# A change to a kernel

A Trainium2 kernel in raw Bass. Each change is traced through the code before it is run; then its result is given, and at the end why.

## The inputs

From the reference program:

~~~python
kernel_name = 'mk_gnn_preln_d2_gnn_r32_f0a046'
~~~

The reference program's inputs, by name, type and shape:

~~~text
x: float32 [3125, 128]
src: int32 [53125]
dst: int32 [53125]
L0_gnn_enc_w1: float32 [128, 128]
L0_gnn_enc_b1: float32 [128]
L0_gnn_enc_w2: float32 [128, 128]
L0_gnn_enc_b2: float32 [128]
L0_gnn_conv_w: float32 [5, 128, 128]
L0_gnn_gru_wih: float32 [384, 128]
L0_gnn_gru_whh: float32 [384, 128]
L0_gnn_gru_bih: float32 [384]
L0_gnn_gru_bhh: float32 [384]
L0_gnn_dec_w1: float32 [128, 128]
L0_gnn_dec_b1: float32 [128]
L0_gnn_dec_w2: float32 [128, 128]
L0_gnn_dec_b2: float32 [128]
L1_gnn_W1: float32 [256, 128]
L1_gnn_b1: float32 [256]
L1_gnn_W2: float32 [128, 256]
L1_gnn_b2: float32 [128]
~~~

## The kernel

This version passes the check below. Parts that the changes do not touch are left out, as marked.

~~~python
import concourse.bass as bass
from concourse import mybir
from contextlib import ExitStack
def gnn_kernel(nc, x, src, dst, edges, row_ends, enc_w1T, enc_b1, enc_w2T, enc_b2, conv_wT, gru_wihT, gru_whhT,
               gru_bih, gru_bhh, dec_w1T, dec_b1, dec_w2T, dec_b2, l1_w1T, l1_b1, l1_w2T, l1_b2, out):
    F32, F16, BF16, I32 = mybir.dt.float32, mybir.dt.float16, mybir.dt.bfloat16, mybir.dt.int32
    FP8 = mybir.dt.float8e3
    ALU, ACT, AX = mybir.AluOpType, mybir.ActivationFunctionType, mybir.AxisListType
    N, F = x.shape
    E = src.shape[0]
    L = conv_wT.shape[0]
    G = 3 * F
    HID = l1_w1T.shape[1]
    P = 128
    GP = 125
# ... lines 16 to 18 left out
    FT = N // P
    LR = N - FT * P
    rows = lambda t: min(P, N - t * P)
    NG = (N + 2 * P - 1) // (2 * P)
    FG = N // (2 * P)
    TL = 2 * NG
# ... lines 25 to 29 left out
    KW = 5
    PW = 128
    NW = N // W
# ... lines 33 to 40 left out
    J = 16
    GW = J // 2
    NBT = (NW + J - 1) // J
# ... lines 44 to 49 left out
    LIMIT = 1000.0
    TC = 4
    CH = [(t, min(TC, T - t)) for t in range(0, T, TC)]
    NC = len(CH)
    width = lambda c: min(TC * P, N - TC * P * c)
# ... lines 55 to 57 left out
    NORMS = [(c, c + 1) for c in range(NC)]
    S0 = 64.0
# ... lines 60 to 63 left out
    with ctx:
        def sb(name, shape, dt):
            return ctx.enter_context(nc.sbuf_tensor(name, shape, dt))
        def sem(name):
            return ctx.enter_context(nc.semaphore(name))
# ... lines 69 to 79 left out
        AT = sb("AT", [128, T * DP + 256 * NG - DP], FP8)
        CT = sb("CT", [128, NG * SC * 2], FP8)
        HT = sb("HT", [128, N], F32)
        H16 = sb("H16", [128, 2, TL, 2, F], F16)
# ... lines 84 to 91 left out
        ident = sb("ident", [128, 128], F32)
# ... lines 93 to 99 left out
        aggS = sb("aggS", [128, TC * P], F32)
# ... lines 101 to 113 left out
        mv = sb("mv", [128, TL, 2], F32)
        lnsc = sb("lnsc", [128, TL], F32)
        chk = sb("chk", [128, 4], F32)
        flag_f = sb("flag_f", [1, 5], F32)
        flag = sb("flag", [1, 1], I32)
        mhalf = sb("mhalf", [128, 1], F32)
        lnb = sb("lnb", [128, TL], F32)
        X32 = H16[:, 1, :, :, :].rearrange("p t h f -> p (t h f)").bitcast(F32).rearrange("p (t f) -> p t f", t=TL)
        S16 = yS[:, :].bitcast(F16).rearrange("p (h n) -> p h n", h=2)
        (B_R, B_Z, B_HN, B_IN, B_E1, B_E2, B_D1, B_L1) = range(8)
        PSA = ctx.enter_context(nc.psum_tensor("PSA", [128, 8, 512], F32))
        PS = [PSA[:, i, :] for i in range(8)]
# ... lines 126 to 140 left out
        wtop = early([GP, KW * PW], F32)
# ... lines 142 to 176 left out
        onesL = late([128, 128], F32)
        dinvB = late([128, N], F32)
        U32 = HT[:, 0:2 * FG * F].rearrange("p (t f) -> p t f", f=F)
        U32L = nS[:, 0:2 * F].rearrange("p (t f) -> p t f", f=F)
# ... lines 181 to 186 stand in the diff
        V16 = H16[:, 0, :, :, :]
        Z16 = late([P, TL, 2 * F], F16).rearrange("p t (h f) -> p t h f", h=2)
# ... lines 189 to 207 left out
        AGG, RB, ZB, NB, IB, TB, CB = (0, 1), 2, 3, 4, 5, 6, 7
        AHEAD = 4
# ... lines 210 to 226 stand in the diff
        steps_set = sem("steps_set"); window_starts = sem("window_starts")
        compares_ready = sem("compares_ready"); samples_counted = sem("samples_counted")
        rows_found = sem("rows_found")
# ... lines 230 to 233 left out
        window_bank_free = sem("window_bank_free")
        ident_set = sem("ident_set"); gate_biases = sem("gate_biases")
        mhalf_set = sem("mhalf_set"); weights_loaded = sem("weights_loaded"); combined_loaded = sem("combined_loaded"); encoder_loaded = sem("encoder_loaded")
# ... lines 237 to 246 stand in the diff
        sum_ready = sem("sum_ready"); sum_copied = sem("sum_copied"); hidden_product = sem("hidden_product")
        reset_product = sem("reset_product"); update_product = sem("update_product")
        input_product = sem("input_product"); reset_gate = sem("reset_gate"); update_gate = sem("update_gate")
        new_gate = sem("new_gate"); reset_hidden = sem("reset_hidden"); new_input = sem("new_input")
# ... lines 251 to 257 stand in the diff
        scales_turned = sem("scales_turned"); scales_stored = sem("scales_stored"); scales_broadcast = sem("scales_broadcast")
        state_moved = [sem(f"state_moved{c}") for c in range(NC)]
        dec1_product = sem("dec1_product"); dec1_relu = sem("dec1_relu"); dec2_product = sem("dec2_product")
        dec2_biased = sem("dec2_biased"); sigmoid_ready = sem("sigmoid_ready")
        input2_ready = sem("input2_ready"); input2_hi = sem("input2_hi"); input2_hi_early = sem("input2_hi_early"); input2_lo = sem("input2_lo")
        sum1_ready = sem("sum1_ready"); sum1_scaled = sem("sum1_scaled"); expand_product = sem("expand_product")
# ... lines 264 to 268 left out
        check_ready = sem("check_ready"); check_summed = sem("check_summed"); flag_ready = sem("flag_ready")
# ... lines 270 to 291 left out
        def general_vector(dve):
            n = [0]
            def link(ins):
                n[0] += 1
                ins.then_inc(general_chain, 1)
                dve.wait_ge(general_chain, n[0])
# ... lines 298 to 305 left out
            def edges(first, to, frm, fi, ti):
                with dve.Fori(0, T) as k:
                    dve.wait_ge(gedges_loaded, (first + k + 1) * 32)
                    dve.sem_inc(general_tick, 1)
                    with dve.Fori(0, EC) as i:
# ... lines 311 to 313 left out
                        else:
                            b = dve.value_load(ebuf[0:1, fi, bass.ds(i, 1)], min_val=0, max_val=N - 1)
                            ins = nc.vector.tensor_tensor(to[:, bass.ds(a, 1)], to[:, bass.ds(a, 1)],
# ... lines 317 to 445 left out
        def general_scalar(act):
            def normalized(k):
                act.wait_ge(gnorm_ready, k + 1)
                if k:
                    act.wait_ge(gnormal_transposed, NC)
                for t in range(T):
                    nc.scalar.activation(gU[:, t, :], gX[:, t, :], ACT.Relu, bias=lnb[0:GP, t:t + 1],
                                         scale=lnsc[0:GP, t:t + 1]).then_inc(gtile_normalized, 1)
                for c, (t0, nt) in enumerate(CH):
                    act.wait_ge(gnormal_transposed, k * NC + c + 1)
                    nc.scalar.activation(gB[:, t0 * GP:(t0 + nt) * GP], PS[TB][:, 0:nt * GP], ACT.Copy).then_inc(gnormal_copied, 1)
# ... lines 457 to 489 left out
        def _(sp):
# ... lines 491 to 495 left out
            sp.dma_start(X32[:, 0:t1, :], x_tiles[:, 0:t1, :]).then_inc(x_loaded[0], 16)
            sp.wait_ge(edges_gathered[0], 16)
            sp.dma_start(X32[:, t1:FT, :], x_tiles[:, t1:FT, :]).then_inc(x_loaded[1], 16)
            for p0, p1 in ((0, LR // 16 * 16), (LR // 16 * 16, LR)):
                sp.dma_start(X32[p0:p1, FT, :], x[FT * P + p0:FT * P + p1, :]).then_inc(x_loaded[1], 16)
            for d, v in ((convT, conv_wT.rearrange("l k m -> k l m")), (wih, gru_wihT)):
                sp.dma_start(d, v).then_inc(combined_loaded, 16)
            for d, v in ((whh[:, :], gru_whhT),
# ... lines 504 to 509 stand in the diff
            for l in range(2):
                sp.dma_start(comb[:, l, :], comb_dram[l, :, :]).then_inc(comb_loaded[l], 16)
            sp.wait_ge(window_bank_free, NGR)
            def columns(t):
                n = P if t < FT else 64
                sp.dma_start_transpose(out=CTP[:, :, t * P:t * P + n],
                                       in_=AT[0:n, t * DP:t * DP + 256 * NG].bitcast(BF16)).then_inc(columns_moved, 16)
            order = [FT] + list(range(FT))
            for t in order[0:5]:
                columns(t)
            for l in range(L - 1):
                for c in range(NC):
# ... lines 522 to 533 left out
                    if l == 0 and c == 5:
                        sp.wait_ge(sum_ready, NC)
                        for p0, p1 in ((0, LR // 16 * 16), (LR // 16 * 16, LR)):
                            sp.dma_start(AT3[64 + p0:64 + p1, FT, :], AT3[p0:p1, FT, :]).then_inc(tail_doubled, 16)
# ... lines 538 to 612 left out
        def _(pool):
# ... lines 614 to 626 left out
            pool.iota(wstart1, [[W * PW, KW]], base=-1, channel_multiplier=W,
                      allow_small_or_imprecise_dtypes=True).then_inc(window_starts, 1)
            pool.iota(iotaP, [[1, 128], [0, 2]], base=0, channel_multiplier=0,
                      allow_small_or_imprecise_dtypes=True).then_inc(onehot_iotas, 1)
            pool.memset(mv[:, :, :], 1.0).then_inc(small_set, 1)
            def gathered(k):
                pool.wait_ge(rows_found, k + 1)
# ... lines 634 to 636 left out
            def roots(n):
                t0, t1 = CH[NORMS[n][0]][0], CH[NORMS[n][1] - 1][0] + CH[NORMS[n][1] - 1][1]
                pool.wait_ge(variances_ready, n + 1)
                pool.tensor_tensor(lnsc[0:P, t0:t1], mv[0:P, t0:t1, 1], mhalf[:, 0:1].to_broadcast([P, t1 - t0]), ALU.pow
                                   ).then_inc(roots_ready, 1)
# ... lines 642 to 651 left out
            pool.memset(deg[:, :], 0.0).then_inc(small_set, 1)
            pool.memset(tail16[:, :], 0.0).then_inc(small_set, 1)
            pool.memset(VP[:, :], 0.0).then_inc(packs_cleared, 1)
# ... lines 655 to 661 stand in the diff
            pool.wait_ge(diag_set, 2)
            pool.affine_select(out=diag[:, :, :], in_=diag[:, :, :], compare_op=ALU.not_equal, fill=1.0,
                               base=0, pattern=[[-1, 2 * P], [1, 2]], channel_multiplier=2).then_inc(diag_set, 1)
            pool.wait_ge(variances_ready, len(NORMS) + 1)
            pool.tensor_tensor(dinv[0:P, :], deg[0:P, :], mhalf[:, 0:1].to_broadcast([P, T]), ALU.pow).then_inc(roots_ready, 1)
            def low_half(c):
                pool.wait_ge(input2_hi_early, c + 1) if c < EARLY else pool.wait_ge(input2_hi, c + 1 - EARLY)
                for u0, nu, k in parts(c):
                    last = pool.tensor_tensor(V16[0:k, u0:u0 + nu, 1, :], hidden2(k, u0, nu),
# ... lines 671 to 682 stand in the diff
                    low_half(c)
            pool.wait_ge(flag_ready, 1)
            with pool.If(pool.value_load(flag[0:1, 0:1], min_val=0, max_val=1000) > 0):
                for k in range(2):
                    pool.wait_ge(gvariances_ready, k + 1)
                    pool.tensor_tensor(lnsc[0:GP, 0:T], mv[0:GP, 0:T, 1], mhalf[0:GP, :].to_broadcast([GP, T]), ALU.pow).then_inc(groots_ready, 1)
# ... lines 689 to 691 left out
        def _(dve):
            n = [0]
            def link(ins):
                n[0] += 1
                ins.then_inc(vector_chain, 1)
                dve.wait_ge(vector_chain, n[0])
            dve.wait_ge(row_ends_loaded, 16)
            link(nc.vector.tensor_scalar(ends, ends_i, -1.0, TOP, ALU.mult, ALU.add))
            dve.wait_ge(window_starts, 1)
            for w0, w1 in ((0, PW), (PW, KW * PW)):
                link(nc.vector.tensor_scalar(full[:, w0:w1], wtop[:, w0:w1], ends[0:GP, 1:2], None, ALU.is_lt))
                nc.vector.scalar_tensor_tensor(part[:, w0:w1], wtop[:, w0:w1], ends[0:GP, 0:1], full[:, w0:w1],
                                               ALU.is_lt, ALU.subtract).then_inc(compares_ready, 1)
            dve.wait_ge(window_starts, 4)
# ... lines 706 to 720 left out
            def first_norm(n):
                c0, c1 = NORMS[n]
# ... lines 723 to 726 left out
                nc.vector.tensor_scalar(mv[0:P, t0:t1, 1], mv[0:P, t0:t1, 1], 1e-5, None, ALU.add).then_inc(variances_ready, 1)
            def keys(k):
# ... lines 729 to 737 left out
                nc.vector.scalar_tensor_tensor(k_, k_, float(W), t_, ALU.is_le, ALU.mult).then_inc(keys_ready, 1)
# ... lines 739 to 748 left out
            def shifts(s):
                t0, nt = CH[s]
# ... lines 751 to 763 stand in the diff
            shifts(0)
            first_norm(1)
            dve.wait_ge(onehot_iotas, 1)
            for b in range(NBT):
# ... lines 768 to 780 stand in the diff
                    j = u0 - CU[c][0]
                    y = yS[0:k, j * F:(j + nu) * F].rearrange("p (t f) -> p t f", t=nu)
                    last = nc.vector.tensor_tensor(y, PS[CB][0:k, j * F:(j + nu) * F].rearrange("p (t f) -> p t f", t=nu),
                                                   dec2b[0:k, :].unsqueeze(1).to_broadcast([k, nu, F]), ALU.add)
# ... lines 785 to 798 left out
            def norm_scales(c):
                t0, nt = CU[c]
                dve.wait_ge(roots_ready, len(NORMS) + 1 + c + 1)
                sc = lnsc[0:P, t0:t0 + nt]
                link(nc.vector.scalar_tensor_tensor(sc, dinvU[0:P, t0:t0 + nt], S1, sc, ALU.mult, ALU.mult))
                nc.vector.scalar_tensor_tensor(lnb[0:P, t0:t0 + nt], mv[0:P, t0:t0 + nt, 0], -1.0, sc,
                                               ALU.mult, ALU.mult).then_inc(scales2_ready, 1)
            def degrees():
                dve.wait_ge(degree_summed, T)
                link(nc.vector.tensor_reduce(chk[0:P, 0:1], deg[0:P, :], AX.X, ALU.add))
                nc.vector.tensor_scalar(deg[0:P, :], deg[0:P, :], 1.0, 1.0, ALU.add, ALU.max).then_inc(variances_ready, 1)
# ... lines 810 to 851 left out
            def decoded_tail():
                for c in range(NC + 2):
                    if c < NC:
                        n0, w = CH[c][0] * P, width(c)
# ... lines 856 to 859 left out
                        nc.vector.scalar_tensor_tensor(aggS[:, 0:w], PS[SUM1[c % 3]][:, 0:w], 1.0 / S1,
                                                       dinvB[:, n0:n0 + w], ALU.mult, ALU.mult).then_inc(sum1_scaled, 1)
                    if c >= 2:
                        t0, nt = CU[c - 2]
                        dve.wait_ge(projected_hi, c - 1)
                        for j in range(nt):
                            k = rows2(t0 + j)
                            last = nc.vector.scalar_tensor_tensor(
                                Z16[0:k, t0 + j, 1, :], PS[IB][0:k, j * F:j * F + F], dinvs[0:k, t0 + j:t0 + j + 1],
                                Z16[0:k, t0 + j, 0, :], ALU.mult, ALU.subtract)
# ... lines 870 to 883 stand in the diff
                    link(nc.vector.scalar_tensor_tensor(OUT[:, u, :], bank[:, 0:F], dinvO[:, u:u + 1], X32[:, u, :],
# ... lines 885 to 890 stand in the diff
                            k = rows2(2 * FG + j)
                            last = nc.vector.scalar_tensor_tensor(
                                OUT[0:k, 2 * FG + j, :], PS[IB][0:k, j * F:j * F + F], dinvU[0:k, 2 * FG + j:2 * FG + j + 1],
                                X32[0:k, 2 * FG + j, :], ALU.mult, ALU.add)
                        last.then_inc(last_output_ready, 1)
            dve.wait_ge(weights_loaded, 8 * 16)
            nc.vector.tensor_tensor(bias[:, 0:2], bias[:, 9:11], bias[:, 12:14], ALU.add)
# ... lines 898 to 900 left out
            dve.wait_ge(encoded_lo, NC)
            link(nc.vector.tensor_reduce(chk[:, 1:2], HT[:, :], AX.X, ALU.max, apply_absolute_value=True))
            link(nc.vector.tensor_scalar(chk[:, 1:2], chk[:, 1:2], LIMIT, None, ALU.is_gt))
            def new_gate_input(q, c):
# ... lines 905 to 907 left out
                nc.vector.scalar_tensor_tensor(rS[:, 0:w], PS[NB][:, 0:w], bias[:, B_HN:B_HN + 1],
                                               rS[:, 0:w], ALU.add, ALU.mult).then_inc(reset_hidden, 1)
                dve.wait_ge(reset_hidden, q + 1)
                dve.wait_ge(input_product, q + 1)
                nc.vector.tensor_tensor(rS[:, 0:w], PS[IB][:, 0:w], rS[:, 0:w], ALU.add).then_inc(new_input, 1)
            def new_state(q, c):
                n0, w = CH[c][0] * P, width(c)
# ... lines 915 to 923 left out
            def state_low(q, c):
                n0, w = CH[c][0] * P, width(c)
# ... lines 926 to 974 left out
            dve.wait_ge(flag_ready, 1)
            with dve.If(dve.value_load(flag[0:1, 0:1], min_val=0, max_val=1000) > 0):
# ... lines 977 to 982 stand in the diff
                pe.wait_ge(compares_ready, 1 if k == 0 else 2)
                nc.tensor.matmul(PS[k][0:PW, 0:NS + 1], part[:, k * PW:(k + 1) * PW], samp,
                                 start=True, stop=True).then_inc(samples_counted, 1)
            def transposed_keys(k):
                if k == 0:
                    pe.wait_ge(ident_set, 2)
                else:
                    pe.wait_ge(state_encoded, (3, 6, NC, NC)[k - 1])
# ... lines 991 to 1006 left out
            def combine(l):
                pe.wait_ge(combined_loaded, 2 * 16)
                pe.wait_ge(comb_copied, l) if l else pe.wait_ge(rows_found, 1)
                nc.tensor.matmul(PS[0][:, 0:G], convT[:, l, :], wih, start=True, stop=True).then_inc(comb_product, 1)
            def encoder(off):
# ... lines 1012 to 1018 stand in the diff
                    for j in range(nt):
                        last = nc.tensor.transpose(PS[EA][:, j * P:j * P + k], X32[0:k, t0 + j, :], ident[0:k, 0:k])
                    last.then_inc(x_transposed, 1)
                if off % 2 == 0 and s >= 1:
                    w1 = width(s - 1)
                    pe.wait_ge(enc1_relu, s)
                    if s >= 2:
                        pe.wait_ge(state_encoded, s - 1)
                    pe.wait_ge(keys_copied, 1 + sum(k < off + ENC for k in KEYS_AT))
                    nc.tensor.matmul(PS[EC2][:, 0:w1], enc2, rS[:, 0:w1], start=True, stop=True).then_inc(enc2_product, 1)
                if off % 2 == 1 and s < NC:
                    pe.wait_ge(x_copied, s + 1)
# ... lines 1031 to 1046 stand in the diff
                        between(t // TC)
                    if ready is not None and t % TC == 0:
                        pe.wait_ge(*ready(t // TC))
                    for h in range(2 if t < FT or l == 0 else 1):
                        last = nc.tensor.matmul(bank[:, 0:w], H16[:, l % 2, t, h, :], AT3[:, t, n0:n0 + w],
# ... lines 1052 to 1054 left out
            def gates(l, q, c):
                n0, w = CH[c][0] * P, width(c)
# ... lines 1057 to 1069 left out
                nc.tensor.matmul(PS[RB][:, 0:w], cl[:, 0:F], aggS[:, 0:w], start=False, stop=True).then_inc(reset_product, 1)
                nc.tensor.matmul(PS[ZB][:, 0:w], cl[:, F:2 * F], aggS[:, 0:w], start=False, stop=True).then_inc(update_product, 1)
                pe.wait_ge(new_input, q) if q else None
                nc.tensor.matmul(PS[IB][:, 0:w], cl[:, 2 * F:G], aggS[:, 0:w], start=True, stop=True).then_inc(input_product, 1)
            def decode1(c):
                n0, w = CH[c][0] * P, width(c)
# ... lines 1076 to 1078 left out
                nc.tensor.matmul(PS[TB][:, 0:w], dec1[:, :], HT[:, n0:n0 + w], start=True, stop=True).then_inc(dec1_product, 1)
# ... lines 1080 to 1090 left out
            def permute_scales():
                pe.wait_ge(roots_ready, len(NORMS) + 1)
# ... lines 1093 to 1095 left out
                nc.tensor.transpose(PS[CB][0:T, 2 * T:2 * T + 128], dinv[:, :], ident[:, :]).then_inc(scales_permuted, 1)
            def last_chunks(l):
                def step(g):
                    if g == 2:
                        gates(l, (l + 1) * NC - 1, NC - 1)
                    if g == NC - 1 and l == 0:
# ... lines 1102 to 1108 stand in the diff
                    pe.wait_ge(window_bank_free, filled(n0 + w))
# ... lines 1110 to 1118 stand in the diff
                    pe.wait_ge(sum_copied, 1)
                for t in range(t0, t0 + nt):
                    for h in range(2):
                        last = nc.tensor.matmul(agg_bank(q)[:, 0:w], H16[:, 0, t, h, :], AT3[:, t, n0:n0 + w],
# ... lines 1123 to 1137 left out
            for l in range(L):
                for c in range(NC):
# ... lines 1140 to 1143 left out
                    if AHEAD < q:
                        n0, w = CH[c][0] * P, width(c)
# ... lines 1146 to 1162 left out
            def expand(c):
                w = width(c)
                pe.wait_ge(sum1_scaled, c + 1)
                if c == 0:
                    pe.wait_ge(weights2_loaded, 48)
                    pe.wait_ge(update_gate, L * NC)
                else:
                    pe.wait_ge(expand_relu, 2 * c)
                for k in range(HID // F):
                    nc.tensor.matmul(PS[RB + k][:, 0:w], w1[:, k * F:(k + 1) * F], aggS[:, 0:w],
                                     start=True, stop=True).then_inc(expand_product, 1)
            def project(c):
                u0, nu = CU[c]
                pe.wait_ge(expand_relu, 2 * (c + 1))
                if c >= 1:
                    pe.wait_ge(projected_lo, c)
                for u in range(u0, u0 + nu):
                    j = u - u0
                    for k in range(HID // F):
                        last = nc.tensor.matmul(PS[IB][0:rows2(u), j * F:(j + 1) * F],
                                                (rS, zS)[k][:, nodes(u, TC * P * c)], w2[:, k, :],
                                                start=(k == 0), stop=(k == 1))
                last.then_inc(project_product, 1)
            def partial_sum(bank, c, halves, g, ready=None):
                n0, w = CH[c][0] * P, width(c)
                if ready is not None:
                    pe.wait_ge(ready, g + 1)
                for u in range(TC * g, TC * g + TC):
                    for h in range(2):
                        nc.tensor.matmul(PS[bank][:, 0:w], halves[:, u, h, :], CT2[:, u // 2, n0:n0 + w, u % 2],
                                         start=(u == 0 and h == 0), stop=False)
            def last_pairs_sum(bank, c, tile, done):
                n0, w = CH[c][0] * P, width(c)
                nc.tensor.matmul(PS[bank][:, 0:w], tile[:, :], CTL[:, n0:n0 + w], start=False, stop=True).then_inc(done, 1)
            pe.wait_ge(sum_copied, L * NC - 1)
            pe.wait_ge(columns_moved, 16 * T)
# ... lines 1199 to 1207 stand in the diff
            partial_sum(SUM1[1], 1, V16, 0)
            decode2(NC - 2)
            partial_sum(SUM1[1], 1, V16, 1)
            decode1(NC - 1)
# ... lines 1212 to 1228 stand in the diff
            partial_sum(SUM1[2], 2, V16, 5)
            last_pairs_sum(SUM1[2], 2, VP, sum1_ready)
            expand(1)
            project(0)
            for c in range(3, NC):
                pe.wait_ge(sum1_scaled, c - 2)
# ... lines 1235 to 1239 left out
            def tile_sum(u, s0, s1):
                for s in range(s0, s1):
                    nc.tensor.matmul(PS[TILES[u % STARTED]][:, 0:2 * F], CT2[:, s // 2, nodes(u), s % 2],
                                     Z16[:, s, :, :].rearrange("p h f -> p (h f)"), start=(s == 0), stop=False)
            def tile_ends(u):
                nc.tensor.matmul(PS[TILES[u % STARTED]][:, 0:F], CTL[:, nodes(u)], ZP[:, :], start=False, stop=True
                                 ).then_inc(sum2_ready, 1)
# ... lines 1247 to 1270 stand in the diff
            for u in range(STARTED, 2 * FG):
# ... lines 1272 to 1277 stand in the diff
                        for h in range(2):
                            nc.tensor.matmul(PS[ZB][:, 0:w], Z16[:, s, h, :], CT2[:, s // 2, n0:n0 + w, s % 2],
                                             start=(s == 0 and h == 0), stop=False)
                    nc.tensor.matmul(PS[ZB][:, 0:w], ZP[:, :], CTL[:, n0:n0 + w], start=False, stop=True).then_inc(last_summed, 1)
                if u == STARTED + 1:
# ... lines 1283 to 1287 left out
            pe.wait_ge(flag_ready, 1)
# ... lines 1289 to 1291 left out
        def _(act):
# ... lines 1293 to 1298 left out
            def decode_hidden(c):
                n0, w = CH[c][0] * P, width(c)
# ... lines 1301 to 1320 left out
            def second_input(c):
                t0, nt = CU[c]
                act.wait_ge(scales2_ready, c + 1)
                for t in range(t0, t0 + nt):
                    k = rows2(t)
                    nc.scalar.activation(hidden2(k, t, 1)[:, 0, :], X32[0:k, t, :], ACT.Relu, bias=lnb[0:k, t:t + 1],
                                         scale=lnsc[0:k, t:t + 1]).then_inc(input2_ready, 1)
# ... lines 1328 to 1341 left out
            def normalized(s):
                t0, nt = CH[s]
                act.wait_ge(shifts_ready, s + 1)
                for t in range(t0, t0 + nt):
                    k = rows(t)
                    last = nc.scalar.activation(X32[0:k, t, :], X32[0:k, t, :], ACT.Relu, bias=lnb[0:k, t:t + 1],
                                                scale=lnsc[0:k, t:t + 1])
                last.then_inc(tile_normalized, 1)
            def encoder(off):
# ... lines 1351 to 1360 left out
                if off % 2 == 0 and s >= 1:
                    n0, w = CH[s - 1][0] * P, width(s - 1)
                    act.wait_ge(enc2_product, s)
                    nc.scalar.activation(HT[:, n0:n0 + w], PS[EC2][:, 0:w], ACT.Identity, bias=bias[:, B_E2:B_E2 + 1]
                                         ).then_inc(state_encoded, 1)
                if off % 2 == 0 and s < NC:
                    w = width(s)
# ... lines 1368 to 1383 stand in the diff
                if q >= 1:
                    act.wait_ge(input_product, q)
                nc.scalar.activation(aggS[:, 0:w], agg_bank(q)[:, 0:w], ACT.Copy, scale=1.0 / S0).then_inc(sum_copied, 1)
            def sigmoids(q, c):
                w = width(c)
# ... lines 1389 to 1391 left out
                nc.scalar.activation(rS[:, 0:w], PS[RB][:, 0:w], ACT.Sigmoid, bias=bias[:, B_R:B_R + 1]).then_inc(reset_gate, 1)
# ... lines 1393 to 1406 left out
            nc.scalar.activation(samp[:, 0:NS], samp_i[:, :, 0], ACT.Copy, bias=TOP, scale=-1.0).then_inc(samples_converted, 1)
            copied_keys(0)
            normalized(0)
# ... lines 1410 to 1417 stand in the diff
                    encoder(b - ENC)
                if b in COMB:
                    act.wait_ge(comb_product, COMB.index(b) + 1)
                    nc.scalar.activation(combS[:, COMB.index(b), :], PS[0][:, 0:G], ACT.Copy).then_inc(comb_copied, 1)
                if b == max(t for t in PART if PART[t][0] == 0) + 1:
# ... lines 1423 to 1426 left out
            for l in range(L):
                for c in range(NC + 2 if l < L - 1 else NC):
# ... lines 1429 to 1440 left out
                    if l == L - 1 and c == NC - 1:
                        decode_hidden(c - 2)
# ... lines 1443 to 1448 stand in the diff
                            act.wait_ge(state_moved[c - 3], 32 * (l + 1))
                        elif c == 2 and l >= 1:
                            act.wait_ge(state_moved[NC - 2], 32 * l)
                        nc.scalar.activation(S16[:, 0, 0:wb] if c - 2 < NC - 1 else tail16[:, 0:LR], HT[:, n0:n0 + wb],
                                             ACT.Copy, scale=S0).then_inc(state_hi, 1)
# ... lines 1454 to 1477 left out
            for c in range(1, NC + 2):
# ... lines 1479 to 1486 left out
                if c >= 2:
# ... lines 1488 to 1490 left out
                    for j in range(nt):
                        k = rows2(t0 + j)
                        last = nc.scalar.activation(Z16[0:k, t0 + j, 0, :], PS[IB][0:k, j * F:j * F + F], ACT.Copy,
                                                    scale=dinvs[0:k, t0 + j:t0 + j + 1])
# ... lines 1495 to 1538 left out
~~~

## The check

Each version is built for the chip and then run in the instruction-level simulator with its race detector on. The run must end, and the outputs must be finite and agree with the reference within bounds. A version can fail by a data race, a semaphore race, a deadlock, NaN or inf, wrong values, a read of memory that it has not written, or a refusal by the build. The simulator fills memory that was never written with NaN and refuses most reads of bytes that still belong to an earlier tile.

## Change 1, to the kernel above

~~~diff
--- before.py
+++ after.py
@@ -181,6 +181,7 @@
         hidden2 = lambda k, u0, nu: U32[0:k, u0:u0 + nu, :] if u0 < 2 * FG else U32L[0:k, u0 - 2 * FG:u0 - 2 * FG + nu, :]
         SUM1, TILES = (1, 0, 6), (0, 7, 4, 1, 6)
         STARTED = len(TILES)
+        CHECKED = 4
         EARLY = 3
         OUT = late([P, TL, F], F32)
         dinvO = late([P, TL], F32)
@@ -210,17 +211,17 @@
         ENC = -1
         KEYS_AT = {5: 1, 11: 2, 17: 3, 23: 4}
         assert all(b + 1 < k * (PW // J) for b, k in KEYS_AT.items())
-        PART = {7: (0, 0), 8: (0, 1), 9: (0, 2), 14: (1, 0), 16: (1, 1)}
-        PART.update({5 + 2 * g: (0, g) for g in range(3, NC)})
-        PART.update({16 + g: (1, g) for g in range(2, NC)})
-        PART.update({23 + g: (2, g) for g in range(NC)})
-        PART.update({30 + g: (3, g) for g in range(NC)})
-        PART.update({37 + g: (4, g) for g in range(NBT - 37)})
-        BEGUN = NBT - 37
+        PART = {7: (0, 0), 8: (0, 1), 15: (1, 0), 17: (1, 1)}
+        PART.update({6 + 2 * g: (0, g) for g in range(2, NC)})
+        PART.update({17 + g: (1, g) for g in range(2, NC)})
+        PART.update({24 + g: (2, g) for g in range(NC)})
+        PART.update({31 + g: (3, g) for g in range(NC)})
+        PART.update({38 + g: (4, g) for g in range(NBT - 38)})
+        BEGUN = NBT - 38
         COMB = [2 + l for l in range(L)]
         assert max(PART) < NBT and len(PART) == AHEAD * NC + BEGUN
         EA, EB, EC2 = 6, 1, 7
-        agg_bank = lambda q: PS[(0, TB, 1, CB)[q] if q < AHEAD else AGG[q % 2]]
+        agg_bank = lambda q: PS[(0, 1, TB, CB)[q] if q < AHEAD else AGG[q % 2]]
         filled = lambda w: 2 * ((w + J * W - 1) // (J * W))
         samples_loaded = sem("samples_loaded")
         row_ends_loaded = sem("row_ends_loaded"); samples_converted = sem("samples_converted")
@@ -237,10 +238,10 @@
         weights2_loaded = sem("weights2_loaded"); x_loaded = [sem("x_loaded0"), sem("x_loaded1")]; x_reloaded = sem("x_reloaded")
         late_ones_set = sem("late_ones_set")
         variances_ready = sem("variances_ready"); roots_ready = sem("roots_ready")
-        shifts_ready = sem("shifts_ready"); tile_normalized = sem("tile_normalized"); scales2_ready = sem("scales2_ready")
+        shifts_ready = sem("shifts_ready"); tile_normalized = sem("tile_normalized"); later_normalized = sem("later_normalized"); scales2_ready = sem("scales2_ready")
         x_transposed = sem("x_transposed"); x_copied = sem("x_copied"); enc1_product = sem("enc1_product")
         enc1_relu = sem("enc1_relu"); enc2_product = sem("enc2_product"); state_encoded = sem("state_encoded")
-        encoded_transposed = sem("encoded_transposed")
+        encoded_moved = sem("encoded_moved")
         encoded_hi = sem("encoded_hi"); encoded_lo = sem("encoded_lo")
         comb_product = sem("comb_product"); comb_copied = sem("comb_copied"); comb_stored = sem("comb_stored")
         comb_loaded = [sem("comb_loaded0"), sem("comb_loaded1")]
@@ -251,7 +252,7 @@
         state_ready = sem("state_ready"); state_hi = sem("state_hi")
         state_lo = sem("state_lo")
         degree_summed = sem("degree_summed"); small_set = sem("small_set")
-        tail_doubled = sem("tail_doubled"); tail_cleared = sem("tail_cleared"); columns_moved = sem("columns_moved")
+        tail_doubled = sem("tail_doubled"); columns_moved = sem("columns_moved")
         scales_permuted = sem("scales_permuted"); scales_spread = sem("scales_spread")
         diag_set = sem("diag_set"); loops_added = sem("loops_added"); last_pairs_packed = sem("last_pairs_packed")
         packs_cleared = sem("packs_cleared"); input2_packed = sem("input2_packed"); projected_packed = sem("projected_packed")
@@ -504,6 +505,12 @@
                          (bias[:, 6:7], dec_b1), (bias[:, 7:9], l1_b1), (bias[:, 9:12], gru_bih), (bias[:, 12:15], gru_bhh),
                          (dec1[:, :], dec_w1T), (dec2[:, :], dec_w2T), (dec2b[:, :], dec_b2.to_broadcast([128, F]))):
                 sp.dma_start(d, v).then_inc(weights_loaded, 16)
+            for c, (t0, nt) in enumerate(CH):
+                w = nt * P
+                sp.wait_ge(encoded_hi, c + 1)
+                sp.dma_start_transpose(out=H16[:, 0, t0:t0 + nt, 0, :], in_=S16[:, 0, 0:w]).then_inc(encoded_moved, 16)
+                sp.wait_ge(encoded_lo, c + 1)
+                sp.dma_start_transpose(out=H16[:, 0, t0:t0 + nt, 1, :], in_=S16[:, 1, 0:w]).then_inc(encoded_moved, 16)
             sp.wait_ge(comb_copied, L)
             sp.dma_start(comb_dram.rearrange("l k m -> k l m"), combS).then_inc(comb_stored, 16)
             sp.wait_ge(comb_stored, 16)
@@ -655,7 +662,6 @@
             pool.memset(ZP[:, :], 0.0).then_inc(packs_cleared, 1)
             pool.memset(AT[:, T * DP:T * DP + 256 * NG - DP], 0.0).then_inc(small_set, 1)
             pool.memset(AT3[:, :, N:DP], 0.0).then_inc(small_set, 1)
-            pool.memset(H16[:, 0, FT, :, :], 0.0).then_inc(tail_cleared, 1)
             pool.wait_ge(input_product, (L - 1) * NC)
             pool.memset(over[:, :], 0.0).then_inc(diag_set, 1)
             pool.memset(diag[:, :, :], 0.0).then_inc(diag_set, 1)
@@ -671,12 +677,14 @@
                                               V16[0:k, u0:u0 + nu, 0, :], ALU.subtract)
                 last.then_inc(input2_lo, 1)
             for c, (t0, nt) in enumerate(CU):
+                if c == 3:
+                    for c1 in range(EARLY):
+                        low_half(c1)
                 pool.wait_ge(variances_ready, len(NORMS) + 2 + c)
                 pool.tensor_tensor(lnsc[0:P, t0:t0 + nt], mv[0:P, t0:t0 + nt, 1], mhalf[:, 0:1].to_broadcast([P, nt]), ALU.pow
                                    ).then_inc(roots_ready, 1)
                 if c == 3:
-                    for c1 in range(4):
-                        low_half(c1)
+                    low_half(c)
                     pool.memset(Z16[:, TL - 2:TL, :, :], 0.0).then_inc(late_ones_set, 1)
                     pool.memset(onesL, 1.0).then_inc(late_ones_set, 1)
                 if c >= 4:
@@ -751,13 +759,21 @@
                 dve.wait_ge(roots_ready, s + 1)
                 nc.vector.scalar_tensor_tensor(lnb[:, t0:t0 + nt], mv[:, t0:t0 + nt, 0], -1.0, lnsc[:, t0:t0 + nt],
                                                ALU.mult, ALU.mult).then_inc(shifts_ready, 1)
+            def normalized(s):
+                t0, nt = CH[s]
+                dve.wait_ge(roots_ready, s + 1)
+                for t in range(t0, t0 + nt):
+                    k = rows(t)
+                    last = nc.vector.tensor_scalar(X32[0:k, t, :], X32[0:k, t, :], mv[0:k, t, 0:1], lnsc[0:k, t:t + 1],
+                                                   ALU.subtract, ALU.mult)
+                last.then_inc(later_normalized, 1)
             def low_encoded(s):
-                t0, nt = CH[s]
-                k = rows(t0)
+                n0, w = CH[s][0] * P, width(s)
                 dve.wait_ge(encoded_hi, s + 1)
-                nc.vector.scalar_tensor_tensor(
-                    H16[0:k, 0, t0:t0 + nt, 1, :], PS[EB][0:k, 0:nt * F].rearrange("p (t f) -> p t f", t=nt), S0,
-                    H16[0:k, 0, t0:t0 + nt, 0, :], ALU.mult, ALU.subtract).then_inc(encoded_lo, 1)
+                if s >= 1:
+                    dve.wait_ge(encoded_moved, 32 * s)
+                nc.vector.scalar_tensor_tensor(S16[:, 1, 0:w], HT[:, n0:n0 + w], S0, S16[:, 0, 0:w], ALU.mult, ALU.subtract
+                                               ).then_inc(encoded_lo, 1)
             dve.wait_ge(small_set, 1)
             first_norm(0)
             keys(0)
@@ -768,13 +784,15 @@
                 onehots(b)
                 if b in KEYS_AT:
                     keys(KEYS_AT[b])
+                if b == 0:
+                    shifts(1)
                 if b % 2 == 1 and (b + 3) // 2 < NC:
                     first_norm((b + 3) // 2)
-                if b % 2 == 0 and b // 2 + 1 < NC:
-                    shifts(b // 2 + 1)
+                if b % 2 == 0 and 2 <= b // 2 + 1 < NC:
+                    normalized(b // 2 + 1)
                 off = b - ENC
-                if off >= 5 and off % 2 == 1 and (off - 5) // 2 < NC:
-                    low_encoded((off - 5) // 2)
+                if off >= 4 and off % 2 == 0 and (off - 4) // 2 < NC:
+                    low_encoded((off - 4) // 2)
             def decoder_bias(c):
                 dve.wait_ge(dec2_product, c + 1)
                 for u0, nu, k in parts(c):
@@ -870,14 +888,6 @@
                         last.then_inc(projected_lo, 1)
                     if c < NC:
                         biased_output(c)
-                link(nc.vector.tensor_reduce(chk[0:P, 2:3], Z16[:, :, 0, :], AX.XY, ALU.max, apply_absolute_value=True))
-                nc.vector.tensor_scalar(chk[0:P, 2:3], chk[0:P, 2:3], LIMIT * S0, None, ALU.is_gt).then_inc(check_ready, 1)
-                dve.wait_ge(check_summed, 1)
-                nc.vector.tensor_scalar(flag_f[:, 0:1], PS[RB][0:1, 0:1], float(E), None, ALU.not_equal)
-                nc.vector.tensor_copy(flag_f[:, 1:2], PS[RB][0:1, 1:2])
-                link(nc.vector.tensor_copy(flag_f[:, 2:4], PS[RB][0:1, 2:4]))
-                link(nc.vector.tensor_reduce(flag_f[:, 4:5], flag_f[:, 0:4], AX.X, ALU.add))
-                nc.vector.tensor_copy(flag[:, :], flag_f[:, 4:5]).then_inc(flag_ready, 1)
                 for u in range(2 * FG):
                     bank = PS[TILES[u % STARTED]]
                     dve.wait_ge(sum2_ready, u + 1)
@@ -885,6 +895,16 @@
                                                         ALU.mult, ALU.add))
                     nc.vector.scalar_tensor_tensor(OUT[:, u, :], bank[:, F:2 * F], dinvO[:, u:u + 1], OUT[:, u, :],
                                                    ALU.mult, ALU.add).then_inc(output_ready, 1)
+                    if u == CHECKED:
+                        link(nc.vector.tensor_reduce(chk[0:P, 2:3], Z16[:, :, 0, :], AX.XY, ALU.max, apply_absolute_value=True))
+                        nc.vector.tensor_scalar(chk[0:P, 2:3], chk[0:P, 2:3], LIMIT * S0, None, ALU.is_gt).then_inc(check_ready, 1)
+                    if u == FG + CHECKED:
+                        dve.wait_ge(check_summed, 1)
+                        nc.vector.tensor_scalar(flag_f[:, 0:1], PS[RB][0:1, 0:1], float(E), None, ALU.not_equal)
+                        nc.vector.tensor_copy(flag_f[:, 1:2], PS[RB][0:1, 1:2])
+                        link(nc.vector.tensor_copy(flag_f[:, 2:4], PS[RB][0:1, 2:4]))
+                        link(nc.vector.tensor_reduce(flag_f[:, 4:5], flag_f[:, 0:4], AX.X, ALU.add))
+                        nc.vector.tensor_copy(flag[:, :], flag_f[:, 4:5]).then_inc(flag_ready, 1)
                     if u == FG - 1:
                         dve.wait_ge(sum2_transposed, 1)
                         for j in range(2):
@@ -977,6 +997,9 @@
                 general_vector(dve)
         @block.tensor
         def _(pe):
+            pe.wait_ge(window_starts, 1)
+            for _ in range(2):
+                nc.tensor.matmul(PS[EA][:, :], wtop[:, 0:128], wtop[:, 0:512], start=True, stop=True)
             pe.wait_ge(window_starts, 4)
             pe.wait_ge(samples_converted, 1)
             for k in range(KW):
@@ -1012,7 +1035,7 @@
                 s, w = off // 2, width(min(off // 2, NC - 1))
                 if off % 2 == 0 and s < NC:
                     t0, nt = CH[s]
-                    pe.wait_ge(tile_normalized, s + 1)
+                    pe.wait_ge(tile_normalized, s + 1) if s < 2 else pe.wait_ge(later_normalized, s - 1)
                     if s >= 1:
                         pe.wait_ge(enc1_relu, s)
                     k = rows(t0)
@@ -1031,16 +1054,6 @@
                     if s == 0:
                         pe.wait_ge(encoder_loaded, 4 * 16)
                     nc.tensor.matmul(PS[EA][:, 0:w], enc1, aggS[:, 0:w], start=True, stop=True).then_inc(enc1_product, 1)
-                if off % 2 == 1 and s >= 1:
-                    t0, nt = CH[s - 1]
-                    pe.wait_ge(state_encoded, s)
-                    if s >= 2:
-                        pe.wait_ge(encoded_lo, s - 1)
-                    k = rows(t0)
-                    for j in range(nt):
-                        last = nc.tensor.transpose(PS[EB][0:k, j * F:(j + 1) * F],
-                                                   HT[:, (t0 + j) * P:(t0 + j) * P + k], ident[:, :])
-                    last.then_inc(encoded_transposed, 1)
             def aggregate(bank, w, n0, l, ready=None, between=None):
                 for t in range(T):
                     if between is not None and t % TC == 0:
@@ -1102,7 +1115,7 @@
                         pe.wait_ge(tail_doubled, 32)
                 return step
             def aggregate_part(q, g):
-                pe.wait_ge(encoded_lo, g + 1)
+                pe.wait_ge(encoded_moved, 32 * (g + 1))
                 t0, nt = CH[g]
                 n0, w = CH[q][0] * P, width(q)
                 if g == 0:
@@ -1110,9 +1123,9 @@
                 if g == 0 and q == 0:
                     pe.wait_ge(comb_copied, L)
                 if g == 0 and q == 1:
+                    pe.wait_ge(rows_found, 2)
+                if g == 0 and q == 2:
                     pe.wait_ge(enc1_relu, NC)
-                if g == 0 and q == 2:
-                    pe.wait_ge(encoded_lo, NC)
                 if g == 0 and q == 3:
                     pe.wait_ge(keys_copied, KW)
                 if g == 0 and q == 4:
@@ -1199,9 +1212,9 @@
             pe.wait_ge(loops_added, NG)
             partial_sum(SUM1[0], 0, V16, 0, input2_lo)
             partial_sum(SUM1[0], 0, V16, 1, input2_lo)
+            partial_sum(SUM1[0], 0, V16, 2, input2_lo)
             decode2(NC - 3)
             gates(L - 1, L * NC - 1, NC - 1)
-            partial_sum(SUM1[0], 0, V16, 2, input2_lo)
             partial_sum(SUM1[0], 0, V16, 3, input2_lo)
             decode1(NC - 2)
             pe.wait_ge(sum_copied, L * NC)
@@ -1212,17 +1225,18 @@
             partial_sum(SUM1[1], 1, V16, 2)
             decode2(NC - 1)
             partial_sum(SUM1[1], 1, V16, 3)
-            for g in (4, 5):
-                partial_sum(SUM1[0], 0, V16, g, input2_lo)
-                partial_sum(SUM1[1], 1, V16, g)
+            partial_sum(SUM1[0], 0, V16, 4, input2_lo)
+            partial_sum(SUM1[1], 1, V16, 4)
             pe.wait_ge(dec1_relu, NC)
             partial_sum(SUM1[2], 2, V16, 0)
+            partial_sum(SUM1[0], 0, V16, 5, input2_lo)
+            partial_sum(SUM1[1], 1, V16, 5)
             partial_sum(SUM1[2], 2, V16, 1)
+            partial_sum(SUM1[2], 2, V16, 2)
             pe.wait_ge(input2_packed, 64)
             pe.wait_ge(last_pairs_packed, 4 * NC)
             last_pairs_sum(SUM1[0], 0, VP, sum1_ready)
             last_pairs_sum(SUM1[1], 1, VP, sum1_ready)
-            partial_sum(SUM1[2], 2, V16, 2)
             partial_sum(SUM1[2], 2, V16, 3)
             expand(0)
             partial_sum(SUM1[2], 2, V16, 4)
@@ -1247,24 +1261,20 @@
             pe.wait_ge(sum1_scaled, 5)
             pe.wait_ge(projected_lo, 4)
             tile_sum(0, 0, 16)
+            expand(NC - 1)
             pe.wait_ge(dec2_biased, NC)
             tile_sum(1, 0, 16)
-            expand(NC - 1)
+            project(NC - 2)
             tile_sum(2, 0, 16)
-            project(NC - 2)
-            pe.wait_ge(sum1_scaled, NC)
             tile_sum(3, 0, 16)
+            project(NC - 1)
             tile_sum(4, 0, 16)
-            project(NC - 1)
             pe.wait_ge(projected_lo, 5)
             for u in range(STARTED):
                 tile_sum(u, 16, 20)
             pe.wait_ge(projected_lo, 6)
             for u in range(STARTED):
                 tile_sum(u, 20, 24)
-            pe.wait_ge(late_ones_set, 2)
-            pe.wait_ge(check_ready, 1)
-            nc.tensor.matmul(PS[RB][0:1, 0:4], onesL[:, 0:1], chk[:, 0:4], start=True, stop=True).then_inc(check_summed, 1)
             pe.wait_ge(projected_packed, 64)
             for u in range(STARTED):
                 tile_ends(u)
@@ -1272,6 +1282,10 @@
                 pe.wait_ge(output_ready, u - STARTED + 1)
                 tile_sum(u, 0, 24)
                 tile_ends(u)
+                if u == CHECKED + STARTED:
+                    pe.wait_ge(late_ones_set, 2)
+                    pe.wait_ge(check_ready, 1)
+                    nc.tensor.matmul(PS[RB][0:1, 0:4], onesL[:, 0:1], chk[:, 0:4], start=True, stop=True).then_inc(check_summed, 1)
                 if u == STARTED:
                     n0, w = CH[NC - 1][0] * P, width(NC - 1)
                     for s in range(0, 24):
@@ -1368,16 +1382,13 @@
                     act.wait_ge(x_transposed, s + 1)
                     if s >= 1:
                         act.wait_ge(enc1_product, s)
-                    nc.scalar.activation(aggS[:, 0:w], PS[EA][:, 0:w], ACT.Copy).then_inc(x_copied, 1)
+                    nc.scalar.activation(aggS[:, 0:w], PS[EA][:, 0:w], ACT.Relu).then_inc(x_copied, 1)
                 if off % 2 == 1 and s >= 1:
-                    t0, nt = CH[s - 1]
-                    k = rows(t0)
-                    act.wait_ge(encoded_transposed, s)
-                    if s == NC:
-                        act.wait_ge(tail_cleared, 1)
-                    nc.scalar.activation(H16[0:k, 0, t0:t0 + nt, 0, :],
-                                         PS[EB][0:k, 0:nt * F].rearrange("p (t f) -> p t f", t=nt),
-                                         ACT.Copy, scale=S0).then_inc(encoded_hi, 1)
+                    n0, w = CH[s - 1][0] * P, width(s - 1)
+                    act.wait_ge(state_encoded, s)
+                    if s >= 2:
+                        act.wait_ge(encoded_moved, 32 * (s - 1))
+                    nc.scalar.activation(S16[:, 0, 0:w], HT[:, n0:n0 + w], ACT.Copy, scale=S0).then_inc(encoded_hi, 1)
             def aggregated(q):
                 w = width(q % NC)
                 act.wait_ge(sum_ready, q + 1)
@@ -1410,8 +1421,8 @@
             encoder(0)
             for b in range(NBT):
                 windows(b)
-                if b % 2 == 0 and b // 2 + 1 < NC:
-                    normalized(b // 2 + 1)
+                if b == 0:
+                    normalized(1)
                 if b - 1 in KEYS_AT:
                     copied_keys(KEYS_AT[b - 1])
                 if 0 <= b - ENC < 2 * (NC + 1):
@@ -1443,6 +1454,8 @@
                     if c >= 2 and l < L - 1:
                         n0, wb = CH[c - 2][0] * P, width(c - 2)
                         act.wait_ge(state_ready, q - 1)
+                        if c == 2 and l == 0:
+                            act.wait_ge(encoded_moved, 32 * NC)
                         if c - 2 == NC - 1 and l >= 1:
                             act.wait_ge(state_moved[NC - 1], 16 * l)
                         elif 0 < c - 2 < NC - 1:
~~~

### Trace

1. The hunks in order.
- `CHECKED = 4` is added.
- `PART`, `BEGUN` and `agg_bank` change: q=1 moves to bank 1 and q=2 to bank TB (6).
- Semaphores: `later_normalized` and `encoded_moved` are new; `encoded_transposed` and `tail_cleared` go.
- SP gains 2·NC transposing DMAs from S16 to `H16[:, 0]`, ahead of the comb store.
- Pool loses the clear of `H16[:, 0, FT]`; low halves 0 to 2 move ahead of root 3.
- DVE gains `normalized(s)`; `low_encoded` writes `S16[:, 1]` from HT, two trips apart.
- The flag code moves into the output loop at u=4 and u=FG+4.
- PE gains two warm-up matmuls on bank EA, a new normalization wait and new bank waits. It loses the EB transposes and reorders partial sums, expands, projects and tile sums. The check matmul moves to u=9.
- ACT uses Relu in `x_copied`, writes `S16[:, 0]`, keeps only `normalized(1)` in the loop, and waits for `encoded_moved` before the first state.

2. Sizes. T tiles of 125 and of 128 both cover N, 2·FG=24 and the tail is at most 64 rows. N=3125, T=25, FT=24, LR=53, NC=7, TL=26 and FG=12 fit. Then W=5 gives 40 window batches. The old q=3 span 30..36 followed by 37 agrees. `sum_copied, L * NC - 1` frees bank 1 for `SUM1[0]` if the last q is even, which L=5 gives (q=34 in bank 0).

3. `PART`. q=0: 7, 8, 10, 12, 14, 16, 18. q=1: 15, 17, 19..23. q=2: 24..30. q=3: 31..37. q=4: 38, 39. There are 30 distinct keys, equal to 4·7+2, and the maximum is 39<40, so both asserts hold. `filled(n0 + w)` needs 7, 13, 20, 26 and 32 batches; the first parts stand at 7, 15, 24, 31 and 38, all later than the batches needed.

4. Encoder pipeline, does it cycle? With off=b+1, ACT writes hi(g) at b=2g+2 and DVE writes lo(g) at b=2g+3. ACT hi(0) is at b=2, lo(0) at b=3, PE reads g=0 at b=7. Middle: hi(3) b=8, lo(3) b=9, read b=12. Last: hi(6) b=14, lo(6) b=15, read b=18. ACT's hi(g) waits for 32·g, which needs lo(g-1) from b=2g+1, an earlier trip. No trip waits for a later one. SP issues the loop before `comb_copied`; the weights are already issued above it, and comb_loaded serves the later gates. No cycle shows.

5. Can another DMA's increments meet `encoded_moved`? The Trainium skill's DMA page warns about two DMAs in flight on one semaphore. Hi(g) and lo(g) may overlap, but PE waits for 32·(g+1), which needs both in full. Hi(g+1) is not issued until ACT passes `act.wait_ge(encoded_moved, 32 * (s - 1))` with that same total. DVE's wait of 32·s is already met when `encoded_hi` reaches s+1. Partial counts cannot stand in.

6. Reuse of S16. Hi(g+1) is written after both moves of g, and lo likewise. The first state write waits for `encoded_moved, 32 * NC`; its low half follows state_hi in role, though the body of `state_low` is left out. The uses of yS inside left-out window lines cannot be checked.

7. Tail. At c=6, w=nt·P=128 while ACT and DVE write only 53 columns. Is 53:128 unwritten? Chunk 5 wrote 0:512 of both halves, so these are finite old values and not NaN. They land in `H16[53:128, 0, 24]`, where zeros stood. Layer 0 multiplies them by `AT3[53:128, 24]`, the rows of source nodes 3125..3199. No edge has such a source, so the counts should be zero. The doubling into rows 64.. waits for `sum_ready, NC`, after all layer 0 sums. The one-hot code is left out, so zero padding rows rest on the meaning of the table. Suspicion mostly closed; it remains the largest numerical risk.

8. Transpose legality: 2-byte fp16, 128 partitions, SBUF destination, issued from SP, offsets in whole 256-byte rows. All new ones are on one stream, which avoids the crossbar corruption rule; the later state moves follow them.

9. Normalization. ACT does s=0, 1; DVE does s=2..6 at b=2..10. `first_norm(2)` is at b=1, ahead of it. PE waits `later_normalized` 1 for s=2 and 5 for s=6, matching five increments. (x-mean)·rstd without Relu is followed by `ACT.Relu` after the transpose; for s=0, 1 Relu twice changes nothing. Both pointer scalars are fp32. Their cross-engine input is covered by `roots_ready`. The mean's write lies in left-out lines, before the variance increment that Pool waits for.

10. Warm-up. Does `window_starts` 1 cover `wtop[:, 0:512]`? DVE after the same wait reads `wtop` to KW·PW=640, so the table's first increment has to cover it. K=125, M=128 and N=512 fp32 fill exactly one bank. Bank 6 is next written by PE's transposes, and matmuls complete in program order.

11. Banks. Bank 1 held sample counts for k=1; `rows_found, 2` frees it, in the pattern of bank 0 and `rows_found, 1`. EB no longer uses it. Bank 6 is last read by enc1_relu 7, now waited for at q=2. q=5 takes bank 1 after q=1, an earlier occupant than before; its wait is left out, but the old occupant q=2 needed a larger sum_copied count. ACT's copy of q=0 comes at b=19, after PE's b=18, and before q=4 waits for it.

12. Pool low halves. `low_half(0..2)` now precede root 3, so input2_hi_early 3 must not need root 3. norm_scales(2) waits for roots through chunk 2 only. PE now waits for input2_lo 3 before the last `gates`. If ACT made hi(2) after the last sigmoids, this would hang. Those ACT lines are left out; the separate early semaphore for exactly three chunks suggests that they come earlier. Not a shown fault.

13. Partial sums. Each g has its `input2_lo` wait in the `SUM1[0]` call before banks 0 and 6 read that g. Bank 6 still starts after `dec1_relu, NC`. No start or stop moves out of its group, and g=5 of all three chunks precedes its last-pairs call.

14. Tile sums. The removed `sum1_scaled, NC` is covered by `expand(NC - 1)`, which waits for sum1_scaled 7. Tile 3 uses bank 1 and chunk 6 used `SUM1[0]`=1, so the order stands. `project(NC - 1)` waits for expand_relu 14, freeing bank 2 for the check.

15. Flag. DVE raises check_ready after u=4. PE's u=9 waits for output_ready 5, then check_ready, then writes bank 2. DVE at u=16 waits check_summed, long after PE's u=9. Bank 2 is not in `TILES`. `sum2_transposed` at u=11 comes from the u=6 region, before any need of the flag. The final flag waits follow the loop on PE. No cycle.

16. Weighing. No printed line shows a fault. The riskiest new access is the tail transpose reading S16 columns 53:128. Chunk 5's full-width writes make it initialized, and the `encoded_hi`, `encoded_lo` and `encoded_moved` waits order it. Remaining doubts are the left-out ACT order for the early high halves (a hang) and the zero rows of AT (wrong values). The forecast is a pass.

Verdict before the run: it passes the check (chance of passing: 80 in 100).

### Result

The version failed with a data race.

~~~text
RaceCondition: Single-core race (core 0)
READ(AT) without proper synchronization with prior op WRITE(AT) which is Pool instruction #33, but this READ is only synchronized with Pool instructions through #28. The current op is SDMA packets on HWDGE queue of SP (qSPDynamicHW) engines 0,1,2,3,4,5,6,7,8,9,10,11,12,13,14,15 (#32 on engine 0).
Prior Instruction I-465 :  PL Memset out=[dt.float8e3@AT_set+78200:[[78400, 128], [1, 200]]] mode=Const constant=0  update:S[small_set]++1
Current Instruction I-103 :  SP DmaTransposeAnt wait:S[window_bank_free]>=79 out=[dt.bfloat16@CT_set+3072:[[40768, 128], [3136, 13], [1, 64]]] in=[dt.bfloat16@AT_set+37536:[[39200, 64], [1, 1664]]] tile_src_rows=16 tile_src_cols=128  update:S[columns_moved]+=16
~~~

## Trying a fix

SP's last-tile `columns(FT)` reads 3328 `AT` columns per row, from bf16 offset 37536, or fp8 75072, to 78400. They include columns 78200 to 78399, cleared by Pool #33 under `small_set`. SP is ordered only through Pool #28; its `window_bank_free` wait says nothing of that clear. Change 1 deleted Pool's later H16 clear and ACT's `tail_cleared` wait at s == NC, which had also ordered the earlier clears. The `AT3[:, :, N:DP]` clear just after #33, in the same read, lost the same order. ACT must wait at the old place: five printed `small_set` increments end with AT3, and `encoded_hi` passes the order to SP. A wait on SP alone would leave `tail16` open.

~~~diff
--- before.py
+++ after.py
@@ -1389,4 +1389,6 @@
                     if s >= 2:
                         act.wait_ge(encoded_moved, 32 * (s - 1))
+                    if s == NC:
+                        act.wait_ge(small_set, 5)
                     nc.scalar.activation(S16[:, 0, 0:w], HT[:, n0:n0 + w], ACT.Copy, scale=S0).then_inc(encoded_hi, 1)
             def aggregated(q):
~~~

The seventh `encoded_hi` now follows both `AT` clears, and SP waits for it before the column moves; ACT's own `tail16` write follows too. Pool formerly reached a later clear for a wait on the same ACT trip, so no new deadlock is likely. The risk is a left-out `small_set` increment, which would make five fall short, or another race hidden behind this one, in the early Pool low halves or the reused S16. Chance of passing: 77 in 100.

The patched version passed the check.

The run confirms that the wait at `s == NC` closes the race; the patched version was not run on a chip. It cures the fault and keeps the change. ACT's last high half waits for clears that it does not touch. "ACT must wait" is false, and "would leave `tail16` open" is likely false: SP could wait before `columns`, and ACT's `state_moved` waits, likely on moves that SP issues later, would order `tail16`.

## Why change 1 failed

The deciding rule is on the Trainium skill's architecture page: engines run in parallel and are synchronized only through semaphores. Before the change, `act.wait_ge(tail_cleared, 1)` protected SP's column reads, because the clear that signalled it followed both `AT` clears in Pool's program order. Likely the later window work carried that order to `window_bank_free`, and so to SP. A chip lacks the order too, so a late Pool could leave stale bytes in the column table; how often, or whether outputs change, is not run.

The trace in hindsight. Step 7 stopped short. Step 1 listed "Pool loses the clear of `H16[:, 0, FT]`" and the loss of `tail_cleared`, and step 7 asked only which values then fill H16. It did not ask what else the removed wait had ordered. Following AT to its readers reaches `in_=AT[0:n, t * DP:t * DP + 256 * NG]`, which for `FT` includes the cleared tail behind SP waits of which no printed one follows that clear. No step visited that read.

Step 16 therefore ranked the wrong access as riskiest, its "No printed line shows a fault" overlooked the removed wait and that read, and its forecast of a pass was false. The recounts of step 3 (30 keys, 7 to 32 batches), step 4 (trips 2g+2 and 2g+3) and step 15 (u=9 and u=16) hold. The doubts about padding rows in step 7 and a hang in step 12 were not faults met in the patched version.

To carry over. When a change removes a wait, with or without the instruction that signals it, list the earlier accesses on the signalling engine that the wait also ordered. For each later access to the same bytes from another engine or DMA queue, unless both only read and not in PSUM, find a wait or a chain of waits that still orders the two.
